# A change to a kernel

A Trainium2 kernel in raw Bass. Each change is traced through the code before it is run; then its result is given, and at the end why.

## The inputs

From the reference program:

~~~python
kernel_name = 'mk_lm_tower_d1_tok_ids256_r4_4ba8a2'
~~~

The reference program's inputs, by name, type and shape:

~~~text
x: int32 [4, 512]
fside_BS_continuous_positions: float32 [4, 512]
L0_tok_emb: float32 [64, 64]
L0_tok_locality_shapes: float32 [64, 4]
L0_tok_w1: float32 [128, 64, 7]
L0_tok_b1: float32 [128]
L0_tok_w2: float32 [64, 128, 5]
L0_tok_b2: float32 [64]
L0_tok_w3: float32 [1, 64, 3]
L0_tok_b3: float32 [1]
L0_tok_multiscale_widths: float32 [4]
L0_tok_scale_weights: float32 [4]
L0_attn_f_in_proj_w: float32 [256, 64]
L0_attn_f_in_proj_b: float32 [256]
L0_attn_f_x_proj_w: float32 [384, 128]
L0_attn_f_x_proj_b: float32 [384]
L0_attn_f_dt_bias: float32 [128]
L0_attn_f_A_log: float32 [128, 16]
L0_attn_f_D_skip: float32 [128]
L0_attn_f_out_proj_w: float32 [64, 128]
L0_attn_f_out_proj_b: float32 [64]
L0_attn_b_in_proj_w: float32 [256, 64]
L0_attn_b_in_proj_b: float32 [256]
L0_attn_b_x_proj_w: float32 [384, 128]
L0_attn_b_x_proj_b: float32 [384]
L0_attn_b_dt_bias: float32 [128]
L0_attn_b_A_log: float32 [128, 16]
L0_attn_b_D_skip: float32 [128]
L0_attn_b_out_proj_w: float32 [64, 128]
L0_attn_b_out_proj_b: float32 [64]
L0_attn_norm_w: float32 [64]
L0_attn_norm_b: float32 [64]
L0_attn_conv_w: float32 [64, 1, 3]
L0_attn_conv_b: float32 [64]
L0_ffn_attention_mask: float32 [8, 1, 1, 1024]
L0_ffn_wr: float32 [64, 1]
L0_ffn_br: float32 [1]
L0_ffn_w1: float32 [64, 256]
L0_ffn_b1: float32 [256]
L0_ffn_w2: float32 [256, 64]
L0_ffn_b2: float32 [64]
~~~

## The kernel

This version passes the check below. Parts that the changes do not touch are left out, as marked.

~~~python
from contextlib import ExitStack
import numpy as np
import concourse.bass as bass
from concourse import mybir
ALU = mybir.AluOpType
ACT = mybir.ActivationFunctionType
F32 = mybir.dt.float32
BF16 = mybir.dt.bfloat16
I32 = mybir.dt.int32
BATCH, SEQ, D = 4, 512, 64
VOCAB = 64
HID = 128
K1, K2, K3 = 7, 5, 3
KD = 3
SCALES = 4
ST = SEQ // 128
TILES = BATCH * ST
DI, HEADS, P_DIM, N_DIM = 128, 8, 16, 16
G = 4
PL = P_DIM // G
FF = 256
CAP = SEQ // 2 - 1
UNITS = 2 * BATCH
LN_EPS = 1e-5
ROUND = 1.5 * 2.0 ** 23
TWO_PI = 6.283185
RE = 6
RT = 6
RX = 5
EARLY = 15
SPLITS = 3
PAIRS = (K1 + 1) // 2
RC = 6
RD = 8
RS = 8
RH = 8
LEAD_DT, LEAD_DECAY = 3, 2
LAG = 5
def columns(parts):
    at, out = 0, {}
    for name, n in parts:
        out[name] = (at, at + n)
        at += n
    return out, at
W128, W128_N = columns(
    [("tok_w1", PAIRS * HID), ("embloc", D + 4), ("tok_w2", K2 * D), ("tok_b1", 1), ("b3", 1), ("widths", SCALES), ("sw", SCALES), ("br", 1),
     ("ffn_w2", 2 * D), ("ffn_b1", 2)]
    + [(f"{d}_{n}", k) for d in "fb" for n, k in
       (("xp_dt", DI), ("xp_B", DI), ("xp_C", DI), ("in_bx", 1), ("in_bz", 1), ("xp_bdt", 1), ("dt_bias", 1),
        ("xp_bB", 1), ("xp_bC", 1), ("D_skip", 1), ("A_log", P_DIM), ("out_w", D))])
W64, W64_N = columns(
    [("w3", K3), ("b2", 1), ("norm_w", 1), ("norm_b", 1),
     ("conv_w", KD), ("conv_b", 1), ("ffn_w1", FF), ("wr", 128), ("ffn_b2", 1)]
    + [(f"{d}_{n}", k) for d in "fb" for n, k in (("in_wx", DI), ("in_wz", DI), ("out_b", 1))])
FIRST = PAIRS * HID + D + 4
C128, C128_N = columns(
    [("sel", PL * 128), ("ssum", PL * 32), ("tri", 128), ("place", TILES), ("eps", 1), ("one", 1), ("mean", D), ("centering", D),
     ("eye", D), ("vocab", 1)])
def make_plan():
    plan = {}
    def add(u, slot, name, v):
        plan.setdefault((u, slot), []).append((name, v))
    def steps(v, u, s, *which):
        for k, n in which:
            add(u, s + k, n, v)
    ln1 = ((0, "ln1_center"), (1, "ln1_square"), (2, "ln1_var"), (3, "ln1_rstd"), (4, "ln1_out"))
    front_in = ((0, "in_proj_x"), (1, "in_proj_z"))
    front = ((0, "silu"), (1, "x_proj_dt"), (2, "x_proj_B"), (2, "softplus_arg"), (3, "softplus_log"), (3, "x_proj_C"),
             (4, "C_out"), (4, "dt_log1p"), (5, "dt_out"), (6, "dtx_out"), (6, "dt_parts"), (7, "dtx_parts"))
    post_f = ((0, "gate"), (1, "out_proj"), (2, "ln2_square"), (3, "ln2_var"), (4, "ln2_rstd"), (5, "ln2_scale"),
              (6, "ln2_out"))
    post_b = ((0, "gate"), (1, "out_proj"), (2, "h2"), (3, "ln3_center"), (4, "ln3_square"), (5, "ln3_var"),
              (6, "ln3_rstd"), (7, "ln3_out"), (8, "residual"))
    ffn = ((0, "ffn_route"), (1, "ffn_route_copy"), (2, "ffn_col"), (3, "ffn_col_copy"), (4, "ffn_rank"),
           (6, "ffn_rank_sum"), (7, "ffn_mask"), (8, "ffn_up"), (9, "ffn_gelu"), (10, "ffn_down"), (11, "ffn_out"))
    last_ffn = ((0, "ffn_route"), (1, "ffn_route_copy"), (2, "ffn_col"), (3, "ffn_col_copy"), (3, "ffn_up"),
                (3, "ffn_rank"), (4, "ffn_gelu"), (5, "ffn_rank_sum"), (6, "ffn_down"), (6, "ffn_mask"), (7, "ffn_out"))
    steps(0, -1, 0, *ln1)
    steps(0, -1, 5, *front_in)
    steps(0, -1, 7, *front)
    steps(1, 0, 0, *ln1)
    steps(1, 0, 5, (0, "in_proj_x"), (0, "in_proj_z"))
    for v in range(UNITS):
        if v + 1 < UNITS:
            steps(v + 1, v, 0 if v else 6, *front)
        if v >= 1:
            steps(v - 1, v, 5, *(post_f if v - 1 < BATCH else post_b))
        if v + 2 < BATCH:
            steps(v + 2, v, 7 if v else 9, *ln1)
        if v < BATCH:
            steps(v, v, 11, (0, "conv"), (1, "conv_out"))
        if v == BATCH:
            steps(v, v, 2, (0, "conv_gelu"))
            for b in range(BATCH):
                steps(b, v, 4 + 3 * b, (0, "conv_add"))
        if v - 2 >= BATCH:
            steps(v - 2, v, 4, *ffn)
        if v + 2 < UNITS:
            steps(v + 2, v, 14, *front_in)
    steps(UNITS - 2, UNITS, 0, *ffn)
    steps(UNITS - 1, UNITS, 0, *post_b)
    steps(UNITS - 1, UNITS, 9, *last_ffn)
    slots = [(-1, s) for s in range(EARLY)] + [(u, s) for u in range(UNITS) for s in range(P_DIM)]
    slots += [(UNITS, s) for s in range(32)]
    return plan, slots
PLAN, SLOTS = make_plan()
CORE_SLOTS = [slot for slot in SLOTS if slot[0] >= 0]
def run(kind, *tiles):
    return [(kind, t) for t in tiles]
TOKEN_ORDER = (
    run("hidden1", 0, 1) + run("amp_exponent", 0) + run("envelope", 0, 1) + run("hidden1", 2, 3) + run("wave", 0, 1)
    + run("envelope", 2, 3) + run("hidden2", 0, 1, 2, 3) + run("wave", 2, 3)
    + run("envelope", 4, 5) + run("wave", 4, 5) + run("context", 0)
    + run("envelope", 6, 7, 8) + run("wave", 6, 7, 8) + run("field_out", 0)
    + run("envelope", 9, 10) + run("slot", 1) + run("envelope", 11) + run("slot", 3)
    + run("wave", 9, 10, 11) + run("field_out", 1)
    + run("envelope", 12, 13) + run("wave", 12, 13) + run("envelope", 14, 15) + run("field_out", 2) + run("wave", 14, 15)
    + run("slot", *range(5, EARLY)) + run("field_out", 3))
SLOTS_PE = {5: range(0, 1), 7: range(1, 3), 8: range(3, 7), 13: range(7, 10), 14: range(10, 12), 15: range(12, EARLY)}
SLOTS_POOL = {8: range(0, 5), 14: range(5, EARLY)}
SLOTS_DVE = {15: range(0, EARLY)}
AMPS_AT = 6
def early(slots):
    return [step for s in slots for step in PLAN.get((-1, s), [])]
SHARED_FILLS = {"ln1_center": ["m1"], "ln1_var": ["v1"], "in_proj_x": ["xi"], "in_proj_z": ["z"], "x_proj_dt": ["dt"],
                "x_proj_B": ["B"],
                "x_proj_C": ["C"], "out_proj": ["o"], "ln2_var": ["v2"], "ln3_center": ["m3"], "ln3_var": ["v3"],
                "conv": ["cv"], "ffn_route": ["w"], "ffn_col": ["wc"], "ffn_rank_sum": ["rank"],
                "ffn_up": ["up0", "up1"], "ffn_down": ["y"]}
def number_fills():
    out, k = {}, 0
    for slot in SLOTS:
        for name, v in PLAN.get(slot, []):
            for product in SHARED_FILLS.get(name, []):
                out[product, v] = k
                k += 1
    return out
FILL = number_fills()
def build(nc, ids, w64, w128, pos, const, out):
    with ExitStack() as ctx:
        def sb(name, shape, dt=F32):
            return ctx.enter_context(nc.sbuf_tensor(name, shape, dt))
        def sem(name):
            return ctx.enter_context(nc.semaphore(name))
        bank = [ctx.enter_context(nc.psum_tensor(f"bank{i}", [128, 512], F32)) for i in range(8)]
        gathered, ctx_logit, conv_ps, field_ps = bank[0:3], bank[3], bank[4:8], bank[0:2]
        dt_rep, dx_rep, y_ps, shared = bank[0:2], bank[2:4], bank[4:6], bank[6:8]
        ids_sb = sb("ids_sb", [128, BATCH, SEQ], I32)
        w64_sb = sb("w64_sb", [64, W64_N])
        w128_sb = sb("w128_sb", [128, W128_N])
        const_sb = sb("const_sb", [128, C128_N])
        pos_sb = sb("pos_sb", [128, BATCH, SEQ])
        def w64c(name, k=None):
            a, b = W64[name]
            return w64_sb[:, a:b] if k is None else w64_sb[:, a + k:a + k + 1]
        def w128c(name, k=None):
            a, b = W128[name]
            return w128_sb[:, a:b] if k is None else w128_sb[:, a + k:a + k + 1]
        def constc(name):
            a, b = C128[name]
            return const_sb[:, a:b]
        tok_w2 = w128c("tok_w2").rearrange("c (k o) -> c k o", k=K2)
        sel = constc("sel").rearrange("r (l n) -> r l n", l=PL)
        ssum = constc("ssum").rearrange("r (l n) -> r l n", l=PL)
        mean64 = constc("mean")[0:D, :]
        centering = constc("centering")[0:D, :]
        hot = sb("hot", [128, BATCH, SEQ + K1 - 1], BF16)
        first = w128_sb[:, 0:FIRST]
        first_rest = sb("first_rest", [128, 2, FIRST])
        first_split = sb("first_split", [128, SPLITS, FIRST], BF16)
        loc = sb("loc", [128, TILES, D + 4])
        center = sb("center", [128, TILES])
        absw = sb("absw", [128, TILES])
        phase = sb("phase", [128, TILES])
        width = sb("width", [128, TILES, SCALES])
        inv_w = sb("inv_w", [128, TILES, SCALES])
        neg_half = sb("neg_half", [128, TILES, SCALES])
        amp_exp = sb("amp_exp", [128, TILES])
        amp_den = sb("amp_den", [128, TILES])
        amp_scale = sb("amp_scale", [128, TILES])
        sw2 = sb("sw2", [128, SCALES])
        scale_w = sb("scale_w", [128, TILES, SCALES])
        neg_b3 = sb("neg_b3", [128, 1])
        ctx_exp = sb("ctx_exp", [128, TILES])
        ctx_den = sb("ctx_den", [128, TILES])
        ctx_sig = sb("ctx_sig", [128, TILES])
        ctx_w = sb("ctx_w", [128, TILES, SCALES])
        amps = sb("amps", [128, TILES, SCALES, D])
        hid1 = sb("hid1", [HID, BATCH, SEQ + K2 - 1])
        hid2 = amps[0:D, :, :, :].rearrange("p j s e -> p (j s e)")[:, 0:BATCH * (SEQ + K3 - 1)].rearrange(
            "p (b t) -> p b t", b=BATCH)
        xd = sb("xd", [128, RX, SEQ])
        nearest = sb("nearest", [128, SCALES, SEQ])
        turn = sb("turn", [128, RT, SCALES, SEQ])
        env = sb("env", [128, RE, SCALES, SEQ])
        h1 = sb("h1", [D, BATCH, SEQ])
        xn = sb("xn", [D, BATCH, SEQ + 2])
        y1n = ids_sb[0:D, :, :].bitcast(F32)
        s_load = [sem(f"s_load{i}") for i in range(6)]
        s_hot = sem("s_hot")
        s_first = sem("s_first")
        s_firsthi = sem("s_firsthi")
        s_pad = sem("s_pad")
        s_gather = sem("s_gather")
        s_ampexp = sem("s_ampexp")
        s_param = sem("s_param")
        s_wgt = sem("s_wgt")
        s_conv1 = sem("s_conv1")
        s_hid1 = sem("s_hid1")
        s_conv2 = sem("s_conv2")
        s_hid2 = sem("s_hid2")
        s_conv3 = sem("s_conv3")
        s_negb3 = sem("s_negb3")
        s_ctxexp = sem("s_ctxexp")
        s_amps = sem("s_amps")
        s_xd = sem("s_xd")
        s_square = sem("s_square")
        s_turned = sem("s_turned")
        s_turn = sem("s_turn")
        s_env = sem("s_env")
        s_sin = sem("s_sin")
        s_wave = sem("s_wave")
        s_last_wave = sem("s_last_wave")
        s_field = sem("s_field")
        s_fielddone = sem("s_fielddone")
        s_h1 = sem("s_h1")
        s_dve = sem("s_dve")
        s_act = sem("s_act")
        s_fill = [sem("s_fill0"), sem("s_fill1")]
        s_evac = [sem("s_evac0"), sem("s_evac1")]
        def filled(eng, product, v):
            eng.wait_ge(s_fill[FILL[product, v] % 2], FILL[product, v] // 2 + 1)
        def evacuated(eng, product, v):
            eng.wait_ge(s_evac[FILL[product, v] % 2], FILL[product, v] // 2 + 1)
        names = ("rstd1 xn sp_arg sp_abs sp_parts dt dtx rest rest2 gate rstd2 sc2 y1n cgelu h1c rstd3 xn3 hx "
                 "rankbits out bias A sel diag outbc outwc").split()
        S = {n: sem("s_" + n) for n in names}
        s_stack = [sem(f"s_stack{g}") for g in range(G)]
        s_outdma = [sem("s_outdma0"), sem("s_outdma1")]
        s_dtrep = sem("s_dtrep")
        s_dxrep = sem("s_dxrep")
        s_decay = sem("s_decay")
        s_drive = sem("s_drive")
        s_state = sem("s_state")
        s_hc = sem("s_hc")
        s_ysum = sem("s_ysum")
        arena = [turn[:, i, :, :].rearrange("p s t -> p (s t)") for i in range(RT)]
        arena += [env[:, i, :, :].rearrange("p s t -> p (s t)") for i in range(RE)]
        def cut(i, rows=128):
            return arena[i][0:rows, :].rearrange("p (a t) -> p a t", t=SEQ)
        xi, sp2 = cut(RT + RE - 2)[:, 0:3], cut(RT + RE - 2)[:, 3:4]
        zs, gated = cut(RT + RE - 1)[:, 0:3], cut(RT + RE - 1)[:, 3:4]
        dt, dtx, rest = (cut(RT - 2)[:, i:i + n] for i, n in ((0, 1), (1, 1), (2, 2)))
        sp = cut(RT - 1)[:, 0:3]
        hot_f = hot[:, :, :].rearrange("p b t -> p (b t)").bitcast(F32)
        ln1_x, ln1_sq, ln1_r = hot_f[0:D, 0:SEQ], hot_f[0:D, SEQ:2 * SEQ], first_split[0:D, :, :].rearrange("p i n -> p (i n)").bitcast(F32)[:, 0:SEQ]
        Bt, Ct = hid1[:, 0:2, 0:SEQ], hid1[:, 2:4, 0:SEQ]
        rest2 = first_rest[:, :, 0:SEQ]
        stack = amps[:, :, :, :].rearrange("p j s e -> p (j s e)").rearrange("p (q g t) -> p q g t", q=2, g=G)
        stack_hi = amps[:, :, :, :].rearrange("p j s e -> p (j s e)").bitcast(BF16).rearrange(
            "p (q g t w) -> p q g t w", q=2, g=G, w=2)[:, :, :, :, 1]
        pool_ = [cut(i)[:, k, :] for i in (*range(RT - 2), *range(RT, RT + RE - 2)) for k in range(4)]
        hacc = cut(RT + RE - 3, D)
        pool_ = pool_[:-4]
        ln_a, ln_b = (cut(RT + RE - 4, D)[:, 2 * i:2 * i + 2] for i in range(2))
        pool_ = pool_[:-4] + [nearest[:, i, :] for i in range(4)] + [xd[:, i, :] for i in range(RX)]
        decay, drive, state, hc = ([pool_.pop(0) for _ in range(n)] for n in (RD, RC, RS, RH))
        wrow = pos_sb[:, 0:1, :]
        bits = [hot[:, t, 0:SEQ] for t in range(ST)]
        tie = sb("tie", [128, ST, 128], BF16)
        ones_bf = sb("ones_bf", [128, D], BF16)
        wcol = sb("wcol", [128, ST])
        ffh = pos_sb[:, 1:3, :]
        ffin = hacc[:, 0:2, :]
        mask = hacc[:, 2, :]
        sel_bf = sb("sel_bf", [128, PL, 128], BF16)
        out_wc = sb("out_wc", [128, D])
        out_wsum = sb("out_wsum", [128, 1])
        out_bc = sb("out_bc", [D, 1])
        diag = sb("diag", [D, KD, D])
        neg_A = sb("neg_A", [128, 2, P_DIM])
        dt_b = sb("dt_b", [128, 2])
        block = ctx.enter_context(nc.Block())
        @block.sync
        def _(sp_):
            sp_.dma_start(first, w128[:, 0:FIRST]).then_inc(s_load[5], 16)
            sp_.dma_start(const_sb[:, :], const).then_inc(s_load[3], 16)
            sp_.dma_start(ids_sb[:, :, :], ids).then_inc(s_load[0], 16)
            sp_.dma_start(w128_sb[:, FIRST:], w128[:, FIRST:]).then_inc(s_load[2], 16)
            sp_.dma_start(w64_sb[:, :], w64).then_inc(s_load[1], 16)
            sp_.dma_start(pos_sb[:, :, :], pos).then_inc(s_load[4], 16)
            sources = (cut(RT - 2)[:, 0:2], cut(RT - 2)[:, 2:4], rest2)
            sp_.wait_ge(s_field, TILES)
            for v in range(UNITS):
                sp_.wait_ge(S["rest2"], 2 * v + 2)
                for g in range(G):
                    if v >= 1:
                        sp_.wait_ge(s_dtrep, P_DIM * (v - 1) + PL * (g + 1))
                        sp_.wait_ge(s_dxrep, P_DIM * (v - 1) + PL * (g + 1))
                    for j, source in enumerate(sources):
                        sp_.dma_start(stack[32 * j:32 * j + 32, :, g, :], source[32 * g:32 * g + 32, :, :])\
                           .then_inc(s_stack[g], 16)
            for b in range(BATCH):
                sp_.wait_ge(S["out"], b + 1)
                sp_.dma_start(out[:, b, :], ffin[:, b % 2, :]).then_inc(s_outdma[b % 2], 16)
            for i in range(2):
                sp_.wait_ge(s_outdma[i], 16 * BATCH // 2)
        @block.tensor
        def _(pe):
            mm = nc.tensor.matmul
            pe.wait_ge(s_first, 1)
            for j in range(TILES):
                b, t = divmod(j, ST)
                pe.wait_ge(s_hot, 2 * b + 2)
                for i in range(SPLITS):
                    last = mm(gathered[j // 6][:, (j % 6) * (D + 4):(j % 6 + 1) * (D + 4)],
                              hot[0:VOCAB, b, K1 // 2 + t * 128:K1 // 2 + (t + 1) * 128],
                              first_split[0:VOCAB, i, PAIRS * HID:], start=i == 0, stop=i == SPLITS - 1)
                last.then_inc(s_gather, 1)
            pe.wait_ge(s_pad, 1)
            def conv1(b):
                for k in range(PAIRS):
                    for i in range(SPLITS):
                        last = mm(conv_ps[b][:, :], first_split[:, i, k * HID:(k + 1) * HID], hot[:, b, 2 * k:2 * k + SEQ],
                                  start=k == 0 and i == 0, stop=k == PAIRS - 1 and i == SPLITS - 1)
                last.then_inc(s_conv1, 1)
            def conv2(b):
                pe.wait_ge(s_hid1, b + 1)
                for k in range(K2):
                    last = mm(conv_ps[b][0:D, :], tok_w2[:, k, :], hid1[:, b, k:k + SEQ], start=k == 0, stop=k == K2 - 1)
                last.then_inc(s_conv2, 1)
            def conv3(b):
                if b == 0:
                    pe.wait_ge(s_load[1], 16)
                    pe.wait_ge(s_load[3], 16)
                    mm(ctx_logit[0:D, TILES:TILES + 1], centering, w64c("f_out_b"), start=True, stop=True)
                pe.wait_ge(s_hid2, b + 1)
                for t in range(ST):
                    for k in range(K3):
                        last = mm(ctx_logit[:, b * ST + t:b * ST + t + 1],
                                  hid2[:, b, t * 128 + k:t * 128 + k + 128], w64c("w3", k),
                                  start=k == 0, stop=k == K3 - 1)
                last.then_inc(s_conv3, 1)
# ... lines 344 to 346 left out
            def fill(product, v, rows, pairs):
                k = FILL[product, v]
                if k >= 2:
                    pe.wait_ge(s_evac[k % 2], k // 2)
                for i, (lhsT, rhs) in enumerate(pairs):
                    last = mm(shared[k % 2][0:rows, 0:rhs.shape[-1]], lhsT, rhs, start=i == 0, stop=i == len(pairs) - 1)
                last.then_inc(s_fill[k % 2], 1)
            def small(name, v):
                d, b = divmod(v, BATCH)
                D_ = "fb"[d]
# ... lines 357 to 362 left out
                elif name == "ln1_var":
                    evacuated(pe, "m1", v)
                    fill("v1", v, D, [(mean64, ln1_sq)])
                elif name in ("in_proj_x", "in_proj_z"):
                    if d == 0:
                        pe.wait_ge(S["xn"], b + 1)
                        x = xn[:, b, 1:SEQ + 1]
                    else:
                        pe.wait_ge(S["y1n"], b + 1)
                        x = y1n[:, b, :]
                    if name == "in_proj_x":
                        fill("xi", v, 128, [(w64c(D_ + "_in_wx"), x)])
                    else:
                        fill("z", v, 128, [(w64c(D_ + "_in_wz"), x)])
                elif name == "x_proj_dt":
# ... lines 378 to 381 left out
                elif name == "x_proj_C":
                    fill("C", v, 128, [(w128c(D_ + "_xp_C"), xi[:, v % 3, :])])
                elif name == "out_proj":
                    pe.wait_ge(S["gate"], v + 1)
                    fill("o", v, D, [(w128c("b_out_w") if d else out_wc[:, :], gated[:, 0, :])])
                elif name == "ln2_var":
                    evacuated(pe, "o", v)
                    fill("v2", v, D, [(mean64, ln_b[:, 0, :])])
                elif name == "ln3_center":
                    evacuated(pe, "o", v)
                    fill("m3", v, D, [(centering, h1[:, b, :])])
                elif name == "ln3_var":
                    evacuated(pe, "m3", v)
                    fill("v3", v, D, [(mean64, ln_b[:, 0, :])])
                elif name == "ffn_route":
                    pe.wait_ge(S["xn3"], b + 1)
                    fill("w", v, 128, [(w64c("wr"), xn[:, b, 1:SEQ + 1])])
                elif name == "ffn_col":
                    evacuated(pe, "w", v)
                    k = FILL["wc", v]
# ... lines 402 to 404 left out
                    last.then_inc(s_fill[k % 2], 1)
                elif name == "ffn_rank_sum":
                    pe.wait_ge(S["rankbits"], b + 1)
                    k = FILL["rank", v]
# ... lines 409 to 413 left out
                    last.then_inc(s_fill[k % 2], 1)
                elif name == "ffn_up":
                    for i in range(2):
                        fill(f"up{i}", v, 128, [(w64c("ffn_w1")[:, i * 128:(i + 1) * 128], xn[:, b, 1:SEQ + 1])])
                elif name == "ffn_down":
                    evacuated(pe, "up0", v)
                    evacuated(pe, "up1", v)
                    w2 = w128c("ffn_w2")
                    fill("y", v, D, [(w2[:, i * D:(i + 1) * D], ffh[:, i, :]) for i in range(2)])
            def replicate(q, c):
                v, p = divmod(c, P_DIM)
                g, l = divmod(p, PL)
                rep, made, used = ((dt_rep, s_dtrep, s_decay), (dx_rep, s_dxrep, s_drive))[q]
                if l == 0:
                    pe.wait_ge(s_stack[g], 16 * SPLITS * (v + 1))
                    if v == 0:
                        pe.wait_ge(S["sel"], g + 2)
                if c >= 2:
                    pe.wait_ge(used, c - 1)
                mm(rep[c % 2][:, :], sel_bf[:, l, :], stack_hi[:, q, g, :], start=True, stop=True).then_inc(made, 1)
            def sum_n(c):
                v, p = divmod(c, P_DIM)
                g, l = divmod(p, PL)
                if p == 0 and v >= 2:
                    pe.wait_ge(S["gate"], v - 1)
                pe.wait_ge(s_hc, c + 1)
                mm(y_ps[v % 2][32 * g:32 * g + 32, :], ssum[:, l, :], hc[c % RH], start=l == 0, stop=l == PL - 1,
                   tile_position=(0, 32 * g)).then_inc(s_ysum, 1)
            for j in range(TILES):
# ... lines 443 to 447 left out
                if j < TILES - 1:
                    pe.wait_ge(s_wave, j + 1)
                else:
                    pe.wait_ge(s_last_wave, 1)
                for s in range(SCALES):
                    last = mm(field_ps[b % 2][0:D, :], amps[:, j, s, :], env[:, j % RE, s, :],
                              start=t == 0 and s == 0, stop=t == ST - 1 and s == SCALES - 1)
                last.then_inc(s_field, 1)
                for name, v in early(SLOTS_PE.get(j, ())):
                    small(name, v)
            pe.wait_ge(s_h1, BATCH)
            for u, s in CORE_SLOTS:
                for name, v in PLAN.get((u, s), []):
                    small(name, v)
                if 0 <= u < UNITS:
                    c = u * P_DIM + s
                    if c == 0:
                        for k in range(LEAD_DT):
                            replicate(0, k)
                            if k == 0:
                                replicate(1, 0)
                    if c + LEAD_DT < UNITS * P_DIM:
                        replicate(0, c + LEAD_DT)
                    if c + 1 < UNITS * P_DIM:
                        replicate(1, c + 1)
                    if c >= LAG:
                        sum_n(c - LAG)
                    if c == UNITS * P_DIM - 1:
                        for k in range(c - LAG + 1, c + 1):
                            sum_n(k)
        @block.vector
        def _(ve):
            v_ = nc.vector
            chain = [0]
            def link(ins):
                chain[0] += 1
                ins.then_inc(s_dve, 1)
                ve.wait_ge(s_dve, chain[0])
# ... lines 486 to 514 left out
            def over_scales(a):
                return a.unsqueeze(2).to_broadcast([128, TILES, SCALES])
            def over_tiles(a):
                return a.unsqueeze(1).to_broadcast([128, TILES, SCALES])
            lshift, lwidth, lamp, lphase = (loc[:, :, D + k] for k in range(4))
            v_.scalar_tensor_tensor(center[:, :], lshift, 0.05, constc("place"), ALU.mult, ALU.add)
            v_.tensor_scalar(phase[:, :], lphase, 0.5, 0.25, ALU.mult, ALU.add)
            link(v_.scalar_tensor_tensor(absw[:, :], lwidth, -1.0, lwidth, ALU.mult, ALU.max))
            link(v_.tensor_tensor(width[:, :, :], over_scales(absw[:, :]), over_tiles(w128c("widths")), ALU.mult))
            link(v_.tensor_scalar(width[:, :, :], width[:, :, :], 1e-5, None, ALU.add))
            link(v_.reciprocal(inv_w[:, :, :], width[:, :, :]))
            v_.scalar_tensor_tensor(neg_half[:, :, :], inv_w[:, :, :], -0.5, inv_w[:, :, :], ALU.mult, ALU.mult).then_inc(s_param, 1)
            def later_constants():
                v_.tensor_scalar(neg_b3[:, :], w128c("b3"), -1.0, None, ALU.mult).then_inc(s_negb3, 1)
                for d in range(2):
                    last = v_.tensor_tensor(dt_b[:, d:d + 1], w128c("fb"[d] + "_xp_bdt"), w128c("fb"[d] + "_dt_bias"), ALU.add)
                last.then_inc(S["bias"], 1)
                v_.memset(sel_bf[SPLITS * 32:128, :, :], 0.0)
                v_.tensor_copy(sel_bf[0:SPLITS * 32, :, :], sel[0:SPLITS * 32, :, :]).then_inc(S["sel"], 1)
                ve.wait_ge(s_load[1], 16)
                link(v_.tensor_reduce(out_wsum[:, :], w128c("f_out_w"), mybir.AxisListType.X, ALU.add))
                link(v_.tensor_scalar(out_wsum[:, :], out_wsum[:, :], -1.0 / D, None, ALU.mult))
                v_.tensor_scalar(out_wc[:, :], w128c("f_out_w"), out_wsum[:, :], None, ALU.add).then_inc(S["outwc"], 1)
                for k in range(KD):
                    last = v_.tensor_scalar(diag[:, k, :], constc("eye")[0:D, :], w64c("conv_w", k), None, ALU.mult)
                last.then_inc(S["diag"], 1)
            def amplitudes():
                link(v_.tensor_tensor(sw2[:, :], w128c("sw"), w128c("sw"), ALU.mult))
                ve.wait_ge(s_ampexp, 1)
                link(v_.tensor_scalar(amp_den[:, :], amp_exp[:, :], 1.0, None, ALU.add))
                link(v_.reciprocal(amp_scale[:, :], amp_den[:, :]))
                link(v_.tensor_tensor(scale_w[:, :, :], over_scales(amp_scale[:, :]), over_tiles(sw2[:, :]), ALU.mult))
                ve.wait_ge(s_ctxexp, 1)
                link(v_.tensor_scalar(ctx_den[:, :], ctx_exp[:, :], 1.0, None, ALU.add))
                link(v_.reciprocal(ctx_sig[:, :], ctx_den[:, :]))
                link(v_.tensor_tensor(ctx_w[:, :, :], over_scales(ctx_sig[:, :]), scale_w[:, :, :], ALU.mult))
# ... lines 551 to 554 left out
            def read(product, v):
                k = FILL[product, v]
                filled(ve, product, v)
                return shared[k % 2], s_evac[k % 2]
            def small(name, v):
                d, b = divmod(v, BATCH)
                D_ = "fb"[d]
                if name == "dt_log1p":
                    if v == 0:
                        ve.wait_ge(s_field, ST * (BATCH - 1))
                        ve.wait_ge(s_wave, ST * (BATCH - 1))
                    ve.wait_ge(S["sp_abs"], v + 1)
                    link(v_.tensor_scalar(sp2[:, 0, :], sp[:, 0, :], 1.0, -1.0, ALU.add, ALU.add))
                    link(v_.tensor_tensor(sp2[:, 0, :], sp2[:, 0, :], sp[:, 0, :], ALU.subtract))
                elif name == "dt_out":
                    ve.wait_ge(S["sp_parts"], v + 1)
                    if v:
# ... lines 572 to 574 left out
                    link(v_.tensor_tensor(sp2[:, 0, :], sp[:, 2, :], sp2[:, 0, :], ALU.subtract))
                    v_.tensor_tensor(dt[:, 0, :], sp2[:, 0, :], sp[:, 1, :], ALU.add).then_inc(S["dt"], 1)
                elif name == "dtx_out":
                    ve.wait_ge(S["dt"], v + 1)
                    v_.tensor_tensor(dtx[:, 0, :], dt[:, 0, :], xi[:, v % 3, :], ALU.mult).then_inc(S["dtx"], 1)
                elif name == "gate":
                    if v:
                        filled(ve, "o", v - 1)
                    ve.wait_ge(s_ysum, P_DIM * (v + 1))
                    link(v_.scalar_tensor_tensor(gated[:, 0, :], xi[:, v % 3, :], w128c(D_ + "_D_skip"), y_ps[v % 2][:, :],
                                                 ALU.mult, ALU.add))
                    v_.tensor_tensor(gated[:, 0, :], gated[:, 0, :], zs[:, v % 3, :], ALU.mult).then_inc(S["gate"], 1)
                elif name == "ln2_scale":
                    ve.wait_ge(S["rstd2"], b + 1)
                    v_.scalar_tensor_tensor(ln_b[:, 0, :], ln_a[:, 0, :], w64c("norm_w"), ln_b[:, 1, :], ALU.mult, ALU.mult)\
                        .then_inc(S["sc2"], 1)
                elif name == "h2":
                    ps, ev = read("o", v)
                    ve.wait_ge(S["h1c"], b + 1)
                    v_.scalar_tensor_tensor(h1[:, b, :], ps[0:D, ::-1], w64c("b_out_b"), h1[:, b, :], ALU.add, ALU.add)\
                        .then_inc(ev, 1)
                elif name == "ln3_out":
                    ve.wait_ge(S["rstd3"], b + 1)
                    v_.tensor_tensor(xn[:, b, 1:SEQ + 1], ln_a[:, 1, :], ln_b[:, 1, :], ALU.mult).then_inc(S["xn3"], 1)
                elif name == "ffn_col_copy":
                    ps, ev = read("wc", v)
                    v_.tensor_copy(wcol[:, :], ps[:, 0:ST]).then_inc(ev, 1)
                elif name == "ffn_mask":
                    ps, ev = read("rank", v)
                    v_.scalar_tensor_tensor(mask[:, :], ps[0:D, :], CAP - 0.5, wrow[0:D, 0, :], ALU.is_lt, ALU.mult).then_inc(ev, 1)
                elif name == "ffn_rank":
                    evacuated(ve, "w", v)
                    evacuated(ve, "wc", v)
# ... lines 608 to 614 left out
                    last.then_inc(S["rankbits"], 1)
                elif name == "ffn_out":
                    ps, ev = read("y", v)
                    if b >= 2:
                        ve.wait_ge(s_outdma[b % 2], 16 * (b // 2))
                    evacuated(ve, "rank", v)
                    v_.scalar_tensor_tensor(ffin[:, b % 2, :], ps[0:D, :], w64c("ffn_b2"), mask[:, :], ALU.add, ALU.mult)\
                        .then_inc(ev, 1)
            def drive_step(c):
                v = c // P_DIM
                if c % P_DIM == 0:
                    evacuated(ve, "B", v)
                ve.wait_ge(s_dxrep, c + 1)
                v_.tensor_tensor(drive[c % RC], dx_rep[c % 2][:, :], Bt[:, v % 2, :], ALU.mult).then_inc(s_drive, 1)
            def scan_step(c):
                ve.wait_ge(s_decay, c + 1)
                ve.wait_ge(s_drive, c + 1)
                if c >= RS:
                    ve.wait_ge(s_hc, c - RS + 1)
                v_.tensor_tensor_scan(state[c % RS], decay[c % RD], drive[c % RC], 0.0,
                                      ALU.mult, ALU.add).then_inc(s_state, 1)
            ve.wait_ge(s_load[4], 16)
            def distance(j):
                if j >= RX:
                    ve.wait_ge(s_env, j - RX + 1)
                v_.tensor_scalar(xd[:, j % RX, :], pos_sb[:, j // ST, :], center[:, j:j + 1], None, ALU.subtract).then_inc(s_xd, 1)
            for j in range(TILES):
# ... lines 642 to 648 left out
                for s in range(SCALES):
                    last = v_.tensor_scalar(turn[:, j % RT, s, :], xd[:, j % RX, :], inv_w[:, j, s:s + 1], phase[:, j:j + 1],
                                            ALU.mult, ALU.add)
                last.then_inc(s_turned, 1)
                if j + 1 < TILES:
                    distance(j + 1)
                ve.wait_ge(s_turned, j + 1)
                v_.tensor_tensor(xd[:, j % RX, :], xd[:, j % RX, :], xd[:, j % RX, :], ALU.mult).then_inc(s_square, 1)
                link(v_.tensor_scalar(nearest[:, :, :], turn[:, j % RT, :, :], ROUND, -ROUND, ALU.add, ALU.add))
                v_.tensor_tensor(turn[:, j % RT, :, :], turn[:, j % RT, :, :], nearest[:, :, :], ALU.subtract).then_inc(s_turn, 1)
                if j == 2:
# ... lines 660 to 675 left out
            for u, s in CORE_SLOTS:
                for name, v in PLAN.get((u, s), []):
                    small(name, v)
                if 0 <= u < UNITS:
                    c = u * P_DIM + s
                    if c == 0:
                        drive_step(0)
                    if c + 1 < UNITS * P_DIM:
                        drive_step(c + 1)
                    scan_step(c)
        @block.scalar
        def _(ac):
            act = nc.scalar.activation
            chain = [0]
            def link(ins):
                chain[0] += 1
                ins.then_inc(s_act, 1)
                ac.wait_ge(s_act, chain[0])
# ... lines 694 to 696 left out
            def hidden1(b):
                ac.wait_ge(s_conv1, b + 1)
                act(hid1[:, b, 2:2 + SEQ], conv_ps[b][:, :], ACT.Gelu, bias=w128c("tok_b1")).then_inc(s_hid1, 1)
            def hidden2(b):
                ac.wait_ge(s_conv2, b + 1)
                act(hid2[:, b, 1:1 + SEQ], conv_ps[b][0:D, :], ACT.Gelu, bias=w64c("b2")).then_inc(s_hid2, 1)
            def envelope(j):
                ac.wait_ge(s_square, j + 1)
                if j >= RE:
                    ac.wait_ge(s_field, j - RE + 1)
                for s in range(SCALES):
                    last = act(env[:, j % RE, s, :], xd[:, j % RX, :], ACT.Exp, scale=neg_half[:, j, s:s + 1])
                last.then_inc(s_env, 1)
            def wave(j):
                ac.wait_ge(s_turn, j + 1)
                act(turn[:, j % RT, :, :], turn[:, j % RT, :, :], ACT.Sin, scale=TWO_PI).then_inc(s_sin, 1)
            def field_out(b):
                ac.wait_ge(s_field, ST * (b + 1))
                act(h1[:, b, :], field_ps[b % 2][0:D, :], ACT.Copy).then_inc(s_h1, 1)
            def read(product, v):
                k = FILL[product, v]
                filled(ac, product, v)
                return shared[k % 2], s_evac[k % 2]
            def rstd(product, v, out_):
                ps, ev = read(product, v)
                act(out_, ps[0:D, :], ACT.Ln, bias=constc("eps")[0:D, :]).then_inc(ev, 1)
                evacuated(ac, product, v)
            def small(name, v):
                d, b = divmod(v, BATCH)
                D_ = "fb"[d]
# ... lines 727 to 735 left out
                elif name == "silu":
                    if v == 0:
                        ac.wait_ge(s_field, ST * (BATCH - 1))
                    if v >= 3:
                        ac.wait_ge(S["gate"], v - 2)
                    for product, bias, to in (("xi", "_in_bx", xi), ("z", "_in_bz", zs)):
                        ps, ev = read(product, v)
# ... lines 743 to 752 left out
                elif name == "softplus_log":
# ... lines 754 to 758 left out
                    if v >= 2:
                        ac.wait_ge(s_drive, P_DIM * (v - 1))
                    act(Bt[:, v % 2, :], ps[:, :], ACT.Identity, bias=w128c(D_ + "_xp_bB")).then_inc(ev, 1)
                elif name == "C_out":
                    ps, ev = read("C", v)
                    if v >= 2:
                        ac.wait_ge(s_hc, P_DIM * (v - 1))
                    act(Ct[:, v % 2, :], ps[:, :], ACT.Identity, bias=w128c(D_ + "_xp_bC")).then_inc(ev, 1)
                elif name == "conv_out":
                    ps, ev = read("cv", v)
                    act(hacc[:, b, :], ps[0:D, :], ACT.Copy).then_inc(ev, 1)
                elif name == "ln2_square":
                    ps, ev = read("o", v)
                    if b:
                        ac.wait_ge(S["sc2"], b)
                    act(ln_a[:, 0, :], ps[0:D, :], ACT.Identity, bias=out_bc[:, :])
                    act(ln_b[:, 0, :], ps[0:D, :], ACT.Square, bias=out_bc[:, :]).then_inc(ev, 1)
                elif name == "ln2_rstd":
                    rstd("v2", v, ln_b[:, 1, :])
                    act(ln_b[:, 1, :], ln_b[:, 1, :], ACT.Exp, scale=-0.5).then_inc(S["rstd2"], 1)
                elif name == "ln2_out":
                    ac.wait_ge(S["sc2"], b + 1)
                    act(y1n[:, b, ::-1], ln_b[:, 0, :], ACT.Identity, bias=w64c("norm_b")).then_inc(S["y1n"], 1)
                elif name == "ln3_square":
                    ps, ev = read("m3", v)
                    if b:
                        ac.wait_ge(S["xn3"], b)
                    act(ln_a[:, 1, :], ps[0:D, :], ACT.Copy)
                    act(ln_b[:, 0, :], ps[0:D, :], ACT.Square).then_inc(ev, 1)
                elif name == "ln3_rstd":
                    if b:
                        ac.wait_ge(S["xn3"], b)
                    rstd("v3", v, ln_b[:, 1, :])
                    act(ln_b[:, 1, :], ln_b[:, 1, :], ACT.Exp, scale=-0.5).then_inc(S["rstd3"], 1)
                elif name == "ffn_route_copy":
                    ps, ev = read("w", v)
                    if b:
                        evacuated(ac, "rank", v - 1)
                    act(wrow[:, 0, :], ps[:, :], ACT.Identity, bias=w128c("br")).then_inc(ev, 1)
                elif name == "conv_gelu":
                    evacuated(ac, "cv", BATCH - 1)
                    act(hacc[:, :, :], hacc[:, :, :], ACT.Gelu, bias=w64c("conv_b")).then_inc(S["cgelu"], 1)
                    nc.scalar.preload_act_table_set("natural_log_exp_and_others")
                elif name == "ffn_gelu":
                    if b:
                        filled(ac, "y", v - 1)
# ... lines 805 to 808 left out
            def decay_step(c):
                d, p = c // P_DIM // BATCH, c % P_DIM
                ac.wait_ge(s_dtrep, c + 1)
                if c >= RD:
                    ac.wait_ge(s_state, c - RD + 1)
                act(decay[c % RD][:, 1:], dt_rep[c % 2][:, 1:], ACT.Exp, scale=neg_A[:, d, p:p + 1]).then_inc(s_decay, 1)
            def context(_):
                ac.wait_ge(s_conv3, BATCH)
                ac.wait_ge(s_negb3, 1)
                act(ctx_exp[:, :], ctx_logit[:, 0:TILES], ACT.Exp, bias=neg_b3[:, :], scale=-1.0).then_inc(s_ctxexp, 1)
                act(out_bc[:, :], ctx_logit[0:D, TILES:TILES + 1], ACT.Copy).then_inc(S["outbc"], 1)
                for d in range(2):
                    last = act(neg_A[:, d, :], w128c("fb"[d] + "_A_log"), ACT.Exp)
                link(last)
                link(act(neg_A[:, :, :], neg_A[:, :, :], ACT.Copy, scale=-1.0))
            def amp_exponent(_):
                ac.wait_ge(s_param, 1)
                act(amp_exp[:, :], loc[:, :, D + 2], ACT.Exp, scale=-1.0).then_inc(s_ampexp, 1)
            def slot(s):
                for name, v in early([s]):
                    small(name, v)
            ac.wait_ge(s_load[1], 16)
            jobs = {"hidden1": hidden1, "hidden2": hidden2, "envelope": envelope, "wave": wave, "context": context, "amp_exponent": amp_exponent,
                    "field_out": field_out, "slot": slot}
            for kind, t in TOKEN_ORDER:
                jobs[kind](t)
            ac.wait_ge(S["A"], 1)
            ac.wait_ge(S["bias"], 1)
            for u, s in CORE_SLOTS:
                for name, v in PLAN.get((u, s), []):
                    small(name, v)
                if 0 <= u < UNITS:
                    c = u * P_DIM + s
                    if c == 0:
                        for k in range(LEAD_DECAY):
                            decay_step(k)
                    if c + LEAD_DECAY < UNITS * P_DIM:
                        decay_step(c + LEAD_DECAY)
        @block.gpsimd
        def _(po):
            tt = nc.gpsimd.tensor_tensor
            def small(name, v):
                d, b = divmod(v, BATCH)
                if name == "ln1_out":
                    po.wait_ge(S["rstd1"], b + 1)
                    tt(xn[:, b, 1:SEQ + 1], ln1_x, ln1_r, ALU.mult).then_inc(S["xn"], 1)
                elif name in ("dt_parts", "dtx_parts"):
                    q = int(name == "dtx_parts")
                    po.wait_ge(S["dtx" if q else "dt"], v + 1)
                    upper = cut(RT - 2)[:, q, :].bitcast(BF16).rearrange("p (t w) -> p t w", w=2)[:, :, 1]
                    tt(rest[:, q, :], cut(RT - 2)[:, q, :], upper, ALU.subtract).then_inc(S["rest"], 1)
# ... lines 860 to 862 left out
                elif name == "conv_add":
                    po.wait_ge(S["cgelu"], 1)
                    tt(h1[:, v, :], h1[:, v, :], hacc[:, v, :], ALU.add).then_inc(S["h1c"], 1)
                elif name == "residual":
                    po.wait_ge(S["xn3"], b + 1)
                    tt(h1[:, b, :], h1[:, b, :], xn[:, b, 1:SEQ + 1], ALU.add).then_inc(S["hx"], 1)
                elif name == "ffn_out":
                    evacuated(po, "y", v)
                    po.wait_ge(S["hx"], b + 1)
                    tt(ffin[:, b % 2, :], ffin[:, b % 2, :], h1[:, b, :], ALU.add).then_inc(S["out"], 1)
            def read_out(c):
                v = c // P_DIM
                if c % P_DIM == 0:
                    evacuated(po, "C", v)
                po.wait_ge(s_state, c + 1)
                if c >= RH:
                    po.wait_ge(s_ysum, c - RH + 1)
                tt(hc[c % RH], state[c % RS], Ct[:, v % 2, :], ALU.mult).then_inc(s_hc, 1)
# ... lines 881 to 886 left out
            for u, s in CORE_SLOTS:
                for name, v in PLAN.get((u, s), []):
                    small(name, v)
                if 0 <= u < UNITS:
                    read_out(u * P_DIM + s)
def constants():
    c = {}
# ... lines 894 to 902 left out
    c["place"] = np.tile(line.reshape(ST, 128).T, (1, BATCH))
# ... lines 904 to 913 left out
def kernel(**inputs):
# ... lines 915 to 918 left out
    def row(a, p=128):
        return np.broadcast_to(a.reshape(1, -1), (p, a.size))
# ... lines 921 to 939 left out
    for d in "fb":
        g = {k[len("L0_attn_f_"):]: v for k, v in x.items() if k.startswith(f"L0_attn_{d}_")}
        xp, xb = g["x_proj_w"][:, perm], g["x_proj_b"][:, None]
        p128 |= {
# ... lines 944 to 946 left out
            f"{d}_xp_bB": xb[DI:2 * DI], f"{d}_xp_bC": xb[2 * DI:], f"{d}_D_skip": g["D_skip"][perm][:, None],
            f"{d}_A_log": g["A_log"].reshape(HEADS, P_DIM, N_DIM).transpose(0, 2, 1).reshape(128, P_DIM),
            f"{d}_out_w": g["out_proj_w"][:, perm].T,
        }
        p64 |= {f"{d}_in_wx": g["in_proj_w"][:DI][perm].T, f"{d}_in_wz": g["in_proj_w"][DI:][perm].T,
                f"{d}_out_b": g["out_proj_b"][:, None]}
    def side_by_side(parts, places):
        return np.ascontiguousarray(np.concatenate([parts[n] for n in places], 1))
# ... lines 955 to 961 left out
    args = [nc.dram_tensor(n, a.shape, mybir.dt.from_np(a.dtype), kind="ExternalInput").ap() for n, a in arrays.items()]
    out = nc.dram_tensor("out", (D, BATCH, SEQ), F32, kind="ExternalOutput").ap()
# ... lines 964 to 967 left out
~~~

## The check

Each version is built for the chip and then run in the instruction-level simulator with its race detector on. The run must end, and the outputs must be finite and agree with the reference within bounds. A version can fail by a data race, a semaphore race, a deadlock, NaN or inf, wrong values, a read of memory that it has not written, or a refusal by the build. The simulator fills memory that was never written with NaN and refuses most reads of bytes that still belong to an earlier tile.

## Change 1, to the kernel above

~~~diff
--- before.py
+++ after.py
@@ -58,31 +58,34 @@
      ("eye", D), ("vocab", 1)])
 def make_plan():
     plan = {}
-    def add(u, slot, name, v):
-        plan.setdefault((u, slot), []).append((name, v))
     def steps(v, u, s, *which):
         for k, n in which:
-            add(u, s + k, n, v)
+            at = (u + (s + k) // P_DIM, (s + k) % P_DIM) if 0 <= u < UNITS else (u, s + k)
+            plan.setdefault(at, []).append((n, v))
     ln1 = ((0, "ln1_center"), (1, "ln1_square"), (2, "ln1_var"), (3, "ln1_rstd"), (4, "ln1_out"))
     front_in = ((0, "in_proj_x"), (1, "in_proj_z"))
     front = ((0, "silu"), (1, "x_proj_dt"), (2, "x_proj_B"), (2, "softplus_arg"), (3, "softplus_log"), (3, "x_proj_C"),
-             (4, "C_out"), (4, "dt_log1p"), (5, "dt_out"), (6, "dtx_out"), (6, "dt_parts"), (7, "dtx_parts"))
-    post_f = ((0, "gate"), (1, "out_proj"), (2, "ln2_square"), (3, "ln2_var"), (4, "ln2_rstd"), (5, "ln2_scale"),
-              (6, "ln2_out"))
-    post_b = ((0, "gate"), (1, "out_proj"), (2, "h2"), (3, "ln3_center"), (4, "ln3_square"), (5, "ln3_var"),
-              (6, "ln3_rstd"), (7, "ln3_out"), (8, "residual"))
+             (4, "C_out"), (4, "dt_log1p"), (5, "dt_out"), (5, "dtx_out"), (6, "dt_parts"), (7, "dtx_parts"))
+    post_f = ((0, "gate"), (3, "out_proj"), (4, "ln2_square"), (5, "ln2_var"), (6, "ln2_rstd"), (7, "ln2_scale"),
+              (10, "ln2_out"))
+    post_b = ((0, "gate"), (3, "out_proj"), (4, "h2"), (7, "ln3_center"), (8, "ln3_square"), (9, "ln3_var"),
+              (10, "ln3_rstd"), (10, "ln3_out"), (11, "residual"))
     ffn = ((0, "ffn_route"), (1, "ffn_route_copy"), (2, "ffn_col"), (3, "ffn_col_copy"), (4, "ffn_rank"),
-           (6, "ffn_rank_sum"), (7, "ffn_mask"), (8, "ffn_up"), (9, "ffn_gelu"), (10, "ffn_down"), (11, "ffn_out"))
-    last_ffn = ((0, "ffn_route"), (1, "ffn_route_copy"), (2, "ffn_col"), (3, "ffn_col_copy"), (3, "ffn_up"),
+           (7, "ffn_rank_sum"), (8, "ffn_mask"), (9, "ffn_up"), (10, "ffn_gelu"), (11, "ffn_down"), (12, "ffn_out"))
+    last_ffn = ((0, "ffn_route"), (1, "ffn_route_copy"), (2, "ffn_col"), (3, "ffn_col_copy"), (4, "ffn_rank"),
+                (6, "ffn_rank_sum"), (7, "ffn_mask"), (8, "ffn_up"), (9, "ffn_gelu"), (10, "ffn_down"), (11, "ffn_out"))
+    last_post = ((0, "gate"), (1, "out_proj"), (2, "h2"), (3, "ln3_center"), (4, "ln3_square"), (5, "ln3_var"),
+                 (6, "ln3_rstd"), (7, "ln3_out"), (8, "residual"))
+    very_last_ffn = ((0, "ffn_route"), (1, "ffn_route_copy"), (2, "ffn_col"), (3, "ffn_col_copy"), (3, "ffn_up"),
                 (3, "ffn_rank"), (4, "ffn_gelu"), (5, "ffn_rank_sum"), (6, "ffn_down"), (6, "ffn_mask"), (7, "ffn_out"))
     steps(0, -1, 0, *ln1)
     steps(0, -1, 5, *front_in)
     steps(0, -1, 7, *front)
     steps(1, 0, 0, *ln1)
-    steps(1, 0, 5, (0, "in_proj_x"), (0, "in_proj_z"))
+    steps(1, 0, 7, (0, "in_proj_x"), (0, "in_proj_z"))
     for v in range(UNITS):
         if v + 1 < UNITS:
-            steps(v + 1, v, 0 if v else 6, *front)
+            steps(v + 1, v, 0 if v else 8, *front)
         if v >= 1:
             steps(v - 1, v, 5, *(post_f if v - 1 < BATCH else post_b))
         if v + 2 < BATCH:
@@ -94,12 +97,12 @@
             for b in range(BATCH):
                 steps(b, v, 4 + 3 * b, (0, "conv_add"))
         if v - 2 >= BATCH:
-            steps(v - 2, v, 4, *ffn)
+            steps(v - 2, v, 3, *ffn)
         if v + 2 < UNITS:
             steps(v + 2, v, 14, *front_in)
-    steps(UNITS - 2, UNITS, 0, *ffn)
-    steps(UNITS - 1, UNITS, 0, *post_b)
-    steps(UNITS - 1, UNITS, 9, *last_ffn)
+    steps(UNITS - 2, UNITS, 0, *last_ffn)
+    steps(UNITS - 1, UNITS, 0, *last_post)
+    steps(UNITS - 1, UNITS, 9, *very_last_ffn)
     slots = [(-1, s) for s in range(EARLY)] + [(u, s) for u in range(UNITS) for s in range(P_DIM)]
     slots += [(UNITS, s) for s in range(32)]
     return plan, slots
~~~

### Trace

1. Hunks, in order.
- `add` is removed. `steps` now wraps `s + k` at 16 into the next unit when `0 <= u < UNITS`.
- `front`: `dtx_out` moves from offset 6 to 5 (DVE, buffer `dtx`, semaphore `S["dtx"]`).
- `post_f`, `post_b`: `out_proj` and its followers move later; they touch `shared`, `ln_a`, `ln_b`, `y1n`, `h1` and `xn`.
- `ffn` is stretched by one slot from `ffn_rank_sum` on. `last_ffn`, `last_post` and `very_last_ffn` are split out for unit UNITS.
- Unit 1's `in_proj` pair moves from (0,5) to (0,7). Unit 1's `front` moves from base 6 to base 8 in unit 0.
- The ffn base in the loop moves from 4 to 3. The tail calls use the new names.
- No buffer, shape or semaphore is added. The fill numbering `FILL` follows the new slots.

2. Does the wrap lose a step? `residual` of `post_b` sits at 5 + 11 = 16, so it becomes (u+1, 0). For v = 7, unit 6's residual goes to (8,0). (8,0) is a legal slot, and `CORE_SLOTS` contains it. `ffn` ends at 3 + 12 = 15. Unit -1's `front` ends at 7 + 7 = 14, below EARLY = 15. Unit 0's `front` ends at 8 + 7 = 15. No step is dropped.

3. Unit 0 fills after the move: slot 7 xi(1), z(1); slot 9 dt(1), m1(2); slot 10 B(1); slot 11 C(1), v1(2), cv(0). Can PE stall at cv(0)? Two fills before it is C(1), so `pe.wait_ge(s_evac[k % 2], k // 2)` needs `C_out` on ACT in slot 12. To reach slot 12, ACT must finish `decay_step(13)` at the end of its slot 11. That needs `s_dtrep` at 14, and `replicate(0, 13)` was issued at PE c = 10. Within slot 12 `C_out` comes first on ACT, and its fill is already issued. This closes.

4. v1(2), two fills after B(1), needs B evacuated. The evacuation of B is in `softplus_log`, ACT slot 11, which is partly left out. The lines printed there need only `s_drive` for v >= 2. ACT at slot 11 needs `decay_step(12)`, hence `replicate(0, 12)` at PE c = 9. Also satisfied.

5. `dtx_out` at DVE slot 13 (8 + 5) waits `S["dt"]` at v + 1 = 2. `dt_out` comes in the same slot and is inserted earlier, so DVE issues it first. The waits under `if v:` in `dt_out` (lines 572 to 574) are left out and not guessed at. The completion wait for the read of `dt` is printed.

6. Now the splitting and stacking for unit 1. POOL's small steps fall at 8 + 6 = 14 (`dt_parts`) and 8 + 7 = 15 (`dtx_parts`). Previously they were at 12 and 13. The consumer chain is:
- sync, v = 1: `sp_.wait_ge(S["rest2"], 2 * v + 2)` = 4. Two parts per unit make 4 only after `dtx_parts` of unit 1. The rest2 lines (860 to 862) are left out, but the target of 2 for v = 0, and `dtx_parts` itself being a source of `rest`, leave no other reading: the third source `rest2` of both halves must exist.
- PE: `replicate(0, c)` with l = 0 waits `s_stack[g], 16 * SPLITS * (v + 1)`. For c = 16, v = 1, g = 0 the target is 96. Unit 0 gives 3 DMAs × 16 = 48, so unit 1's stack DMAs for g = 0 must complete.

7. When does PE ask for c = 16? `replicate(0, c + LEAD_DT)` with LEAD_DT = 3 asks at PE c = 13. Its place in the body is before `replicate(1, c + 1)`, which is `replicate(1, 14)`. So until unit 1 is stacked, PE has issued dx replicas only up to 13 (from c = 12), and `s_dxrep` stays at 14.

8. Can POOL reach its slot 15 steps with `s_dxrep` = 14? POOL's loop runs the small steps of a slot and then `read_out(u * P_DIM + s)`. Before slot 15's `dtx_parts` it must pass `read_out(14)`.
- `read_out(14)`: `po.wait_ge(s_state, c + 1)` = 15.
- `s_state` = 15 needs `scan_step(14)` on DVE, which waits `s_drive` at 15.
- `drive_step(14)`, issued at DVE c = 13, waits `s_dxrep` at 15.
- `s_dxrep` = 15 needs `replicate(1, 14)`, queued on PE behind `replicate(0, 16)`.
- `replicate(0, 16)` waits `s_stack[0]` at 96, which waits `S["rest2"]` at 4, which waits `dtx_parts` behind `read_out(14)`.
The chain returns to its start. Each sequencer works through its stream in order, so no wait can be bypassed.

9. Check that the old placement was free of this: `dtx_parts` at slot 13 sits behind `read_out(12)`, needing `drive_step(12)` and `replicate(1, 12)`, issued at PE c = 11, before c = 13. That closed with one slot to spare (slot 14 would need `replicate(1, 13)` at c = 12). The new base of 8 passes the limit by one. Moving `dtx_out` one slot earlier helps DVE only; the POOL offset stayed at 7.

10. Do later units share it? For v >= 1 the front base is 0, so `dtx_parts` is at slot 7, far ahead of c = 13. Only unit 0 is hit, and it comes first.

11. Remaining places, briefly. `post_f` ends at 5 + 10 = 15 with `ln2_out`. For v = 3 (unit 4), `y1n` of batch 3 precedes its `in_proj` at (5,14); for batch 0, `ln2_out` at (1,15) precedes (2,14). `gate` at slot 5 needs `s_ysum` for the previous unit, and `sum_n` lags by 5, so c − 5 = 15 is issued at the end of PE slot 4: reached. None of these matters before the stall in unit 0.

12. Could a race show up before the stall? Up to unit 0 slot 13, the moved steps are unit 1's `in_proj` pair and front, in the same relative order and with the same waits: `S["xn"]` at 2, the fill numbering, and `s_evac`. No unordered pair appears in the printed lines. The cycle is certain on every schedule, since it consists only of program order and semaphore counts. The forecast is that the run halts near slot 13 of unit 0, with PE waiting on `s_stack[0]`, POOL on `s_state`, DVE on `s_dxrep` and sync on `rest2`.

Verdict before the run: it deadlocks (chance of passing: 4 in 100).

### Result

The version deadlocked.

~~~text
DeadlockException: Deadlock detected!
simulate(): machine quiescent with 6 timeline(s) still parked — deadlock:
  Core 0: SP waits for PL, PL waits for DVE, DVE waits for PE, PE waits for SP.
  Core 0: SP is stuck at I-74 (EventSemaphore, just before kernel.py:304): s_rest2 (Sem147) is 2 and must be >= 4. PL I-3967 (TensorTensor, kernel.py:865) would add 1, but comes 3 instructions after I-3962, where PL is stuck; 13 more instructions would add to it.
  Core 0: PL is stuck at I-3962 (EventSemaphore, just before kernel.py:883): s_state (Sem175) is 13 and must be >= 14. DVE I-2089 (TensorScalarPtr, kernel.py:637) would add 1, but comes 2 instructions after I-2085, where DVE is stuck; 114 more instructions would add to it.
  Core 0: DVE is stuck at I-2085 (TensorTensor, kernel.py:631): s_dxrep (Sem172) is 14 and must be >= 15. PE I-650 (Matmult, kernel.py:436) would add 1, but comes 2 instructions after I-647, where PE is stuck; 113 more instructions would add to it.
  Core 0: PE is stuck at I-647 (EventSemaphore, just before kernel.py:436): s_stack0 (Sem165) is 48 and must be >= 96. SP I-75 (DMACopy, kernel.py:304) would add 16, but comes 1 instruction after I-74, where SP is stuck; 20 more instructions would add to it.
  Core 0: ACT is stuck at I-3290 (EventSemaphore, just before kernel.py:817): s_dtrep (Sem171) is 16 and must be >= 17. PE I-648 (Matmult, kernel.py:436) would add 1, but comes 1 instruction after I-647, where PE is stuck; 111 more instructions would add to it.
~~~

## Trying a fix

Step 8 found this cycle, but PL stops one slot earlier: s_state 13 against 14 is `read_out(13)`, since DVE's `drive_step(14)` (s_dxrep 14 against 15) precedes `scan_step(13)`. Both parts must therefore precede `read_out(13)`. Offset 5 supplies that and keeps base 8; base 7 alone leaves `dtx_parts` late.

~~~diff
--- before.py
+++ after.py
@@ -66,5 +66,5 @@
     front_in = ((0, "in_proj_x"), (1, "in_proj_z"))
     front = ((0, "silu"), (1, "x_proj_dt"), (2, "x_proj_B"), (2, "softplus_arg"), (3, "softplus_log"), (3, "x_proj_C"),
-             (4, "C_out"), (4, "dt_log1p"), (5, "dt_out"), (5, "dtx_out"), (6, "dt_parts"), (7, "dtx_parts"))
+             (4, "C_out"), (4, "dt_log1p"), (5, "dt_out"), (5, "dtx_out"), (5, "dt_parts"), (5, "dtx_parts"))
     post_f = ((0, "gate"), (3, "out_proj"), (4, "ln2_square"), (5, "ln2_var"), (6, "ln2_rstd"), (7, "ln2_scale"),
               (10, "ln2_out"))
~~~

Both parts run in POOL slot 13. They need DVE's slot 13 steps, which need only `drive_step(13)` and `replicate(1, 13)` from PE c = 12, so s_rest2 reaches 4 before `replicate(0, 16)` is needed. Fill numbers stay the same. Later units run the parts in slot 5, behind the same semaphores. The risk is a left-out wait around `dt_out` or rest2, or a later fault in the stretched post or ffn steps; the printed fill waits appear to close. Chance of passing: 84 in 100.

The patched version passed the check.

The run confirms that moving both parts to offset 5 breaks the cycle and that no later fault follows in the simulator; the patched version was not run on a chip. The patch cures the fault and keeps base 8. It gives up the slot or more that Pool had between DVE's outputs and the parts, for units 1 to 7. The forecast's "which need only `drive_step(13)`" is false: those steps also follow `scan_step(12)` and wait for `S["sp_parts"]`.

## Why change 1 failed

The deciding rule comes from the loop bodies: the Pool steps that feed the stack DMAs of the next unit must be issued before the first `read_out` that needs a dx replica queued behind `replicate(0, 16)`. Base 6 protected the first kernel: `dtx_parts` followed `read_out(12)`, whose replica was already issued. A chip would hang too: each queue stops in program order at its wait, and the Trainium skill's "Debugging Trainium Hangs" names unsatisfiable semaphore waits as a cause.

The trace in hindsight. The forecast was right, with the right cycle; steps 6 to 8 decided it.

Step 8 holds as a cycle, but `read_out(14)` is not the link where Pool stops: it stops one slot earlier, as the try says.

Step 9 stops short in "needing `drive_step(12)` and `replicate(1, 12)`, issued at PE c = 11": the last needs are `drive_step(13)` and `replicate(1, 13)`, at c = 12. So it is false in "one slot to spare" (none; slot 14 deadlocks too) and "passes the limit by one" (two).

Step 6 inferred the left-out `rest2` lines; the message confirms target 4 and value 2. Steps 4 and 5 touched left-out lines. Step 12 is false in "with the same waits" as far as the fill numbering goes: m1(2) is now filled before B(1) and C(1), where it used to follow them, so the semaphores or counts in their waits change. The deadlock does not rest on this. Step 11's later units were first reached in the patched version, which passed with the `post_f`, `post_b` and `ffn` offsets of the change.

To carry over. When a change delays the steps that feed the next unit's stack DMAs, find the lookahead `replicate(0, c + LEAD_DT)` that needs them, and trace what Pool must pass first, counting that DVE issues `drive_step(c + 1)` ahead of `scan_step(c)`.
